# A change to a kernel

A Trainium2 kernel in raw Bass. Each change is traced through the code before it is run; then its result is given, and at the end why.

## The inputs

The reference program's inputs, by name, type and shape:

~~~text
x: float32 [8, 128, 128]
ctx_1024: float32 [8, 128, 128]
g_xattn: float32 [1]
g_ffn: float32 [1]
L0_xattn_Wq: float32 [128, 128]
L0_xattn_bq: float32 [128]
L0_xattn_Wk: float32 [128, 128]
L0_xattn_bk: float32 [128]
L0_xattn_Wv: float32 [128, 128]
L0_xattn_bv: float32 [128]
L0_xattn_Wo: float32 [128, 128]
L0_xattn_bo: float32 [128]
L0_ffn_gate_w: float32 [16, 128]
L0_ffn_gate_bias: float32 [16]
L0_ffn_w1: float32 [16, 96, 128]
L0_ffn_w2: float32 [16, 128, 96]
L0_ffn_w3: float32 [16, 96, 128]
L0_ffn_ws1: float32 [96, 128]
L0_ffn_ws2: float32 [128, 96]
L0_ffn_ws3: float32 [96, 128]
~~~

## The kernel

This version passes the check below. Parts that the changes do not touch are left out, as marked.

~~~python
from contextlib import ExitStack
import numpy as np
import concourse.bass as bass
from concourse import mybir
F32 = mybir.dt.float32
F32R = mybir.dt.float32r
I32 = mybir.dt.int32
BF16 = mybir.dt.bfloat16
ALU = mybir.AluOpType
ACT = mybir.ActivationFunctionType
AX_X = mybir.AxisListType.X
B, S, D = 8, 128, 128
H = 16
DK = D // H
NT = B * S
NHALF = 2
HB = B // NHALF
HT = NT // NHALF
QT = NT // 4
NQ = NT // QT
QB = QT // S
HP = H // 2
NE, NI, NG = 16, 96, 4
EG = NE // NG
TOP_G, TOP_E = 2, 4
SCALE = 2.5
EPS = 1e-5
PARTS = 3
MPARTS = 2
SLOTS = {"q": (0, 0, 0, 1, 1, 2), "k": (0, 1, 2, 0, 1, 0)}
NS = len(SLOTS["q"])
KROWS = NS * DK
MROWS = KROWS + MPARTS
NBLK = NE * NI // 128 + 1
SENT, MASKED, TAKEN = -3e38, -1e38, 3e38
def rows_of(k):
    return (NE * NI, NE * NI + NI) if k == 0 else ((k - 1) * 128, k * 128)
def flamingo(nc, x, k_pack, ctxT1, w_pack, vectors, w13T, w2T, out):
    with ExitStack() as stack:
        def sb(name, shape, dt=F32):
            return stack.enter_context(nc.sbuf_tensor(name, shape, dt))
        def sem(name):
            return stack.enter_context(nc.semaphore(name))
# ... lines 44 to 51 left out
        x2_sb = sb("x2_sb", [128, B, D])
# ... lines 53 to 57 left out
        tg = sb("tg", [128, 2])
# ... lines 59 to 61 left out
        w2hi, w2lo = sb("w2hi", [128, NBLK, D], F32R), sb("w2lo", [128, NBLK, D], F32R)
        identF, identB = sb("identF", [128, 128]), sb("identB", [128, 128], BF16)
        rest = sb("rest", [128, 2, QT])
        part = {"q": sb("qpart", [128, 2, NS, QT], BF16), "k": sb("kpart", [128, 2, NS, QT], BF16)}
        QS = [sb(f"QS{h}", [128, HP, 2, HT], BF16) for h in range(NHALF)]
        KS = [sb(f"KS{h}", [128, HP, HT], BF16) for h in range(NHALF)]
        v_pad = sb("v_pad", [128, B, H, 32])
        PT = sb("PT", [128, 2, H, S])
# ... lines 70 to 72 left out
        OA = sb("OA", [128, 4 * S])
# ... lines 74 to 79 left out
        nt = sb("nt", [128, 3, B])
        x2T = sb("x2T", [128, HT])
        x2hi = [sb(f"x2hi{h}", [128, HT], F32R) for h in range(NHALF)]
        x2lo = [sb(f"x2lo{h}", [128, HT], F32R) for h in range(NHALF)]
        eneg = sb("eneg", [128, HB, NE])
        score = sb("score", [128, HB, NE])
# ... lines 86 to 98 left out
        combpart = sb("combpart", [128, HB, PARTS, NE], BF16)
        combT = [sb(f"combT{h}", [PARTS * NE, HT], BF16) for h in range(NHALF)]
        sel = sb("sel", [PARTS * NE, NE, NI], BF16)
        products = QS[0][:, :, :, :].bitcast(F32).rearrange("p a b c -> p (a b c)")\
            .rearrange("p (i q) -> p i q", q=HT)
        hact, silu = products[:, 0:HBUF, :], products[:, HBUF:HBUF + 2, :]
        su = KS[0][:, :, :].bitcast(F32).rearrange("p a b -> p (a b)")\
            .rearrange("p (i q) -> p i q", q=HT)
        hhi, hlo = sb("hhi", [128, HBUF, HT], F32R), sb("hlo", [128, HBUF, HT], F32R)
        yT = PT[:, 0, 0:HB, :].rearrange("p h q -> p (h q)")
        o_sb = xb_sb
        scr = {t: [nc.dram_tensor(f"scr_{t}{c}", [H * DK, NS * QT], BF16, kind="Internal").ap()
                   for c in range(NQ)] for t in "qk"}
        ps = stack.enter_context(nc.psum_tensor("ps", [128, 8, 512], F32))
# ... lines 113 to 130 left out
        s1_done, max_read = sem("s1_done"), sem("max_read")
        parts_done, mt_done, mt_copied = sem("parts_done"), sem("mt_done"), sem("mt_copied")
        m_in = [sem("m_in0"), sem("m_in1")]
        s2_done, exp_done, pv_done, oa_ready = (sem("s2_done"), sem("exp_done"), sem("pv_done"),
                                                sem("oa_ready"))
        ot_done, on_ready, onT_done, onT_ready = (sem("ot_done"), sem("on_ready"), sem("onT_done"),
                                                  sem("onT_ready"))
        wo_done, x2_done = sem("wo_done"), sem("x2_done")
        x2T_ps, x2T_copied, x2hi_ready, x2lo_ready = (sem("x2T_ps"), sem("x2T_copied"),
                                                      sem("x2hi_ready"), sem("x2lo_ready"))
        logit_done, eneg_ready, comb_ready = sem("logit_done"), sem("eneg_ready"), sem("comb_ready")
        combT_ps, combT_ready = sem("combT_ps"), sem("combT_ready")
        g_done, u_done, c_done = sem("g_done"), sem("u_done"), sem("c_done")
        silu_done, u_read, h_done = sem("silu_done"), sem("u_read"), sem("h_done")
        hhi_done, hlo_done, hy_done = sem("hhi_done"), sem("hlo_done"), sem("hy_done")
        yT_ready, y_ps, out_ready, out_sent = (sem("yT_ready"), sem("y_ps"), sem("out_ready"),
                                               sem("out_sent"))
        block = stack.enter_context(nc.Block())
        S1B, S2B, OB, TB, MB = (0, 6), 2, 4, 5, 7
        YB, TYB = (6, 7), 6
        GB, UB, CB = (0, 2), (1, 3), (4, 5)
        combT_bank = ps[0:PARTS * NE, MB, 0:HT // 2].bitcast(BF16)
        def mT_ps(b):
            return ps[0:2 * MPARTS * HP, TB if b < 3 else OB, S:S + S // 2].bitcast(BF16)
        def bank(n, cols=512):
            return ps[:, n, 0:cols]
        def set_stacks(eng, c):
            cols = slice(QT * (c % 2) // 2, QT * (c % 2) // 2 + QT // 2)
            eng.memset(KS[c // 2][:, :, :].bitcast(F32)[:, :, cols], ONES2).then_inc(stack_set[c], 1)
            eng.memset(QS[c // 2][:, :, :, :].bitcast(F32)[:, :, :, cols], 0.0)\
                .then_inc(stack_set[c], 1)
        def ctxT(first, n):
            if first < QT:
                return k_sb[:, D + 2 + first:D + 2 + first + n]
            return ctx1_sb[:, first - QT:first - QT + n]
        def tok(b):
            return b // HB, slice((b % HB) * S, (b % HB + 1) * S)
        def routed(s):
            return s - s // NBLK
        def wait_u_read(eng, s):
            if s >= 0 and s % NBLK:
                eng.wait_ge(u_read, routed(s))
            elif s >= 0:
                eng.wait_ge(h_done, s + 1)
        PROJ = [(t, c) for c in range(NQ) for t in "kq"]
        PROJ_BANK = {("k", 0): 0, ("q", 0): 1, ("k", 1): 4, ("q", 1): 5, ("k", 2): 3, ("q", 2): 4}
        MID, LOW = {"q": (3, 4), "k": (1, 4)}, {"q": 5, "k": 2}
        def proj_ps(t, c):
            cols = slice(QT * (c == 3), QT * (c == 3) + QT)
            return ps[:, PROJ_BANK[t, min(c, 2)], cols]
        def gather(eng, n):
            t, c = PROJ[n]
            cols = slice(QT * (c % 2), QT * (c % 2) + QT)
            eng.wait_ge(scr_out[t][c], 16)
            eng.wait_ge(stack_set[c], 2)
            for ph in range(2):
                src = scr[t][c][HP * DK * ph:HP * DK * (ph + 1), :]
                rows = slice(64 * ph, 64 * ph + KROWS)
                eng.dma_start(QS[c // 2][rows, :, ph, cols] if t == "q" else KS[c // 2][rows, :, cols],
                              src.rearrange("(h d) (s t) -> (d s) h t", d=DK, s=NS)
                              ).then_inc(stacked[t][c], 16)
        @block.sync
        def _(sp):
            sp.dma_start(x_sb[:, 0:QB, :], x[0:QB].rearrange("b s d -> s b d")).then_inc(x0_in, 16)
            sp.dma_start(k_sb[:, :], k_pack).then_inc(kp_in, 16)
            sp.dma_start(x_sb[:, QB:B, :], x[QB:B].rearrange("b s d -> s b d")).then_inc(x1_in, 16)
            sp.dma_start(ctx1_sb[:, :], ctxT1).then_inc(ctx1_in, 16)
            def spread(n):
                t, c = PROJ[n]
                if n < SPLIT_BY_DVE:
                    sp.wait_ge(slots_ready, n + 1)
                else:
                    sp.wait_ge(low_ready, n - SPLIT_BY_DVE + 1)
                sp.wait_ge(first_copied, n + 1)
                sp.dma_start(scr[t][c], part[t][:, c % 2, :, :].rearrange("p s t -> p (s t)"))\
                    .then_inc(scr_out[t][c], 16)
            spread(0)
            spread(1)
            gather(sp, 0)
            spread(2)
            gather(sp, 1)
            spread(3)
            gather(sp, 2)
            gather(sp, 3)
            spread(4)
            spread(5)
            for b in range(B):
                h, ts = tok(b)
                sp.wait_ge(mt_copied, b + 1)
                for ph in range(2):
                    n = MPARTS * HP
                    sp.dma_start(QS[h][64 * ph + KROWS:64 * ph + MROWS, :, ph, ts],
                                 mT_sb[n * ph:n * ph + n, b % 2, :]).then_inc(m_in[b % 2], 16)
                if b == 0:
                    spread(6)
                    spread(7)
            for h in range(NHALF):
                sp.wait_ge(out_ready, h + 1)
                sp.dma_start(out[HB * h:HB * h + HB].rearrange("b s d -> s b d"),
                             o_sb[:, HB * h:HB * h + HB, :]).then_inc(out_sent, 16)
            sp.wait_ge(out_sent, 16 * NHALF)
        @block.gpsimd
        def _(pool):
            steps = [0]
            def step(ins):
                steps[0] += 1
                ins.then_inc(pool_step, 1)
                pool.wait_ge(pool_step, steps[0])
            step(pool.memset(identF[:, :], 0.0))
            pool.affine_select(out=identF[:, :], in_=identF[:, :], compare_op=ALU.not_equal, fill=1.0,
                               base=0, pattern=[[-1, 128]], channel_multiplier=1).then_inc(ident_ready, 1)
            pool.wait_ge(ident_ready, 1)
            pool.tensor_copy(identB[:, :], identF[:, :]).then_inc(bident_ready, 1)
            set_stacks(pool, 1)
            step(pool.memset(v_pad[:, :, :, :], 0.0))
            pool.memset(v_pad[:, :, :, DK:DK + 1], 1.0).then_inc(vpad_ready, 1)
            pool.wait_ge(ln_ready, 1)
            for b in range(2 * QB, B):
                pool.tensor_scalar(xn_sb[:, b, :], x_sb[:, b, :], mv[:, b, 0:1], nt[:, 1, b:b + 1],
                                   ALU.subtract, ALU.mult).then_inc(xn_rest_ready, 1)
            for c in range(2, NQ):
                set_stacks(pool, c)
            for n in range(SPLIT_BY_DVE, len(PROJ)):
                t, c = PROJ[n]
                pool.wait_ge(mid_ready, n - SPLIT_BY_DVE + 1)
# ... lines 256 to 263 left out
            pool.wait_ge(tanh_ready, 1)
            step(pool.tensor_scalar(bo_sb, bo_sb, tg[:, 0:1], None, ALU.mult))
            pool.wait_ge(x0_in, 16)
            pool.wait_ge(x1_in, 16)
# ... lines 268 to 294 left out
            w2_sb = w_stage[:, :].rearrange("p (k n) -> p k n", n=D)
            pool.tensor_tensor(w2lo[0:NI, 0, :], w2_sb[0:NI, 0, :], w2hi[0:NI, 0, :].bitcast(F32),
                               ALU.subtract)
            pool.tensor_tensor(w2lo[:, 1:NBLK, :], w2_sb[:, 1:NBLK, :],
                               w2hi[:, 1:NBLK, :].bitcast(F32), ALU.subtract).then_inc(wsplit, 1)
            def low_x2(h):
                pool.wait_ge(x2T_copied, h + 1)
                pool.wait_ge(x2hi_ready, h + 1)
                pool.tensor_tensor(x2lo[h][:, :], x2T[:, :], x2hi[h][:, :].bitcast(F32),
                                   ALU.subtract).then_inc(x2lo_ready, 1)
            low_x2(0)
            for s in range(2 * NBLK - 2):
                r = rows_of(s % NBLK)
                n = r[1] - r[0]
                pool.wait_ge(hhi_done, s + 1)
                if s >= HBUF:
                    pool.wait_ge(hy_done, s + 1 - HBUF)
                pool.tensor_tensor(hlo[0:n, s % HBUF, :], hact[0:n, s % HBUF, :],
                                   hhi[0:n, s % HBUF, :].bitcast(F32), ALU.subtract).then_inc(hlo_done, 1)
                if s == X2T_AT - 1:
                    low_x2(1)
        @block.scalar
        def _(act):
# ... lines 318 to 320 left out
            def first_part(n):
                t, c = PROJ[n]
                act.wait_ge(kproj if t == "k" else qproj, min(c, 2) + 1)
                if c >= 2:
                    act.wait_ge(scr_out[t][c - 2], 16)
                if c == 3:
                    act.wait_ge(rest_ready, n - 1)
                act.activation(part[t][:, c % 2, 0, :], proj_ps(t, c), ACT.Identity,
                               bias=bk_sb if t == "k" else bq_sb).then_inc(proj_moved, 1)
            def copy_first_part(n):
                t, c = PROJ[n]
                to = slice(1, 3) if t == "q" else slice(3, 6, 2)
                act.wait_ge(proj_moved, n + 1)
                act.activation(part[t][:, c % 2, to, :],
                               part[t][:, c % 2, 0:1, :].broadcast_to([128, 2, QT]),
                               ACT.Copy).then_inc(first_copied, 1)
            def second_part(n):
                t, c = PROJ[n]
                one, other = MID[t]
                act.wait_ge(rest_ready, n + 1)
                act.activation(part[t][:, c % 2, one:other + 1:other - one, :],
                               rest[:, n % 2, :].unsqueeze(1).broadcast_to([128, 2, QT]),
                               ACT.Copy).then_inc(mid_ready, 1)
            def guess_rstd(n, cols):
                act.wait_ge(var_ready, n + 1)
                act.activation(lnv[:, cols], nt[:, 0, cols], ACT.Ln).then_inc(rstd_guess, 1)
                act.wait_ge(rstd_guess, 2 * n + 1)
                act.activation(rstd[:, cols], lnv[:, cols], ACT.Exp, scale=-0.5).then_inc(rstd_guess, 1)
            def move_xnT(n):
                cols = XN_COLS[n]
                act.wait_ge(xnT_ps, n + 1)
                act.activation(xnT[:, cols], bank(2 + n % 2, cols.stop - cols.start),
                               ACT.Copy).then_inc(xnT_ready, 1)
            guess_rstd(0, slice(0, QB))
            act.dma_start(w_stage[:, 0:NE * NI + NI], w13T[:, 0, :]).then_inc(w1_in, 16)
# ... lines 356 to 373 left out
            def high_weights(i, part_no):
                if i < 2:
                    act.wait_ge((w1_in, w3_in)[i], 16)
                    half = (NE * NI + NI) // 2
                    cols = slice(half * part_no, half * part_no + half)
                    ins = act.activation(w13hi[:, i, cols], w_stage[:, cols], ACT.Copy)
                elif part_no == 0:
                    act.wait_ge(w2_in, 32)
                    act.activation(w2hi[0:NI, 0, :], w_stage[0:NI, 0:D], ACT.Copy)
                    ins = act.activation(w2hi[:, 1:7, :].rearrange("p k n -> p (k n)"),
                                         w_stage[:, D:7 * D], ACT.Copy)
                else:
                    ins = act.activation(w2hi[:, 7:NBLK, :].rearrange("p k n -> p (k n)"),
                                         w_stage[:, 7 * D:NBLK * D], ACT.Copy)
                ins.then_inc(whi_ready, 1)
            def move_maxima(b):
                act.wait_ge(mt_done, b + 1)
                if b >= 2:
                    act.wait_ge(m_in[b % 2], 32 * (b // 2))
                act.activation(mT_sb[:, b % 2, :], mT_ps(b), ACT.Copy).then_inc(mt_copied, 1)
            def exponentials(b, c):
                act.wait_ge(s2_done, 2 * b + c + 1)
                if b >= 2 and c == 0:
                    act.wait_ge(pv_done, b - 1)
                act.activation(PT[:, b % 2, :, :].rearrange("k (p h) q -> k h p q", p=2)
                               [:, 4 * c:4 * c + 4, :, :],
                               ps[:, S2B:S2B + 2, :].rearrange("k n (h p q) -> k n h p q", h=2, p=2)
                               .rearrange("k n h p q -> k (n h) p q"), ACT.Exp, scale=DK ** -0.5).then_inc(exp_done, 1)
            def move_values(b):
                act.wait_ge(pv_done, b + 1)
                if b:
                    act.wait_ge(ot_done, b)
                act.activation(OA[:, :], bank(OB), ACT.Copy).then_inc(oa_ready, 1)
            def move_onT(b):
                act.wait_ge(onT_done, b + 1)
                act.wait_ge(mt_done, min(b + 4, B))
                if b:
                    act.wait_ge(wo_done, b)
                act.activation(onT[:, :], bank(OB, S), ACT.Copy).then_inc(onT_ready, 1)
            def move_x2T(h):
                act.wait_ge(x2T_ps, h + 1)
                if h:
                    act.wait_ge(x2lo_ready, h)
                    act.wait_ge(logit_done, h)
                act.activation(x2T[:, :], bank(MB), ACT.Copy).then_inc(x2T_copied, 1)
                act.activation(x2hi[h][:, :], bank(MB), ACT.Copy).then_inc(x2hi_ready, 1)
            def sigmoid_exp(h):
                act.wait_ge(logit_done, h + 1)
                act.activation(eneg[:, :, :], ps[:, MB, 0:HB * NE].rearrange("p (t e) -> p t e", e=NE),
                               ACT.Exp, scale=-1.0).then_inc(eneg_ready, 1)
            def move_combT(h):
                act.wait_ge(combT_ps, h + 1)
                act.activation(combT[h][:, :], combT_bank, ACT.Copy).then_inc(combT_ready, 1)
            def silus(s):
                r = rows_of(s % NBLK)
                n = r[1] - r[0]
                act.wait_ge(g_done, s + 1)
                wait_u_read(act, s - 2)
                act.activation(silu[0:n, s % 2, :], ps[0:n, GB[s % 2], :],
                               ACT.Silu).then_inc(silu_done, 1)
            def high_h(s):
                r = rows_of(s % NBLK)
                n = r[1] - r[0]
                act.wait_ge(h_done, s + 1)
                if s >= HBUF:
                    act.wait_ge(hy_done, s + 1 - HBUF)
                act.activation(hhi[0:n, s % HBUF, :], hact[0:n, s % HBUF, :], ACT.Copy).then_inc(hhi_done, 1)
            def move_yT(h):
                act.wait_ge(hy_done, NBLK * (h + 1))
                if h:
                    act.wait_ge(y_ps, h)
                act.activation(yT[:, :], bank(YB[h]), ACT.Copy).then_inc(yT_ready, 1)
            for i in range(B):
                if i >= 4:
                    move_onT(i - 4)
                if i:
                    move_maxima(i - 1)
                if i == 1:
                    second_part(6)
                    second_part(7)
                    act.wait_ge(vec_in, 16)
                    act.activation(tg[:, :], gates, ACT.Tanh).then_inc(tanh_ready, 1)
                    act.preload_act_table_set("natural_log_exp_and_others")
                    high_weights(0, 0)
                    high_weights(0, 1)
                if i >= 2:
                    exponentials(i - 2, 0)
# ... lines 461 to 469 left out
                if i == 2:
                    for n in range(4, len(PROJ)):
                        gather(act, n)
            move_onT(B - 4)
            move_maxima(B - 1)
            exponentials(B - 2, 0)
            guess_rstd(2, slice(0, HB))
            move_values(B - 3)
            exponentials(B - 2, 1)
# ... lines 479 to 487 left out
            move_onT(B - 1)
            silus(1)
            high_h(0)
            for s in range(2, EARLY):
                silus(s)
                if s == EARLY - 2:
                    move_combT(0)
            for s in range(EARLY, 2 * NBLK):
                if s == EARLY:
                    for early in range(1, EARLY - 2):
                        high_h(early)
                silus(s)
                if s == X2T_AT:
                    move_x2T(1)
                high_h(s - 2)
                if s == LOGITS_AT:
                    sigmoid_exp(1)
                if s == COMBT_AT:
                    move_combT(1)
                if s == NBLK + DOWN_LAG + 1:
                    move_yT(0)
            high_h(2 * NBLK - 2)
            high_h(2 * NBLK - 1)
            move_yT(1)
        @block.vector
        def _(dve):
            steps = [0]
            def step(ins):
                steps[0] += 1
                ins.then_inc(dve_step, 1)
                dve.wait_ge(dve_step, steps[0])
            def mark(ins):
                steps[0] += 1
                ins.then_inc(dve_step, 1)
            set_stacks(dve, 0)
            def ln_stats(src, b):
                return dve.bn_stats(stats[:, b, :], src[:, b, :])
            def ln_variance(cols):
                for b in range(cols.start, cols.stop):
                    ins = dve.bn_aggr(mv[:, b, :], stats[:, b, :])
                step(ins)
                dve.tensor_scalar(nt[:, 0, cols], mv[:, cols, 1], EPS, None, ALU.add).then_inc(var_ready, 1)
            def newton_step(to, r, cols):
                step(dve.tensor_tensor(nt[:, 2, cols], r, r, ALU.mult))
                step(dve.scalar_tensor_tensor(nt[:, 2, cols], nt[:, 2, cols], -0.5, nt[:, 0, cols],
                                              ALU.mult, ALU.mult))
                step(dve.scalar_tensor_tensor(to, nt[:, 2, cols], 1.5, r, ALU.add, ALU.mult))
            def ln_refine(n, cols, for_pool=None):
                dve.wait_ge(rstd_guess, 2 * n + 2)
                newton_step(nt[:, 1, cols], rstd[:, cols], cols)
                if for_pool:
                    dve.tensor_copy(nt[:, 2, cols], nt[:, 1, cols]).then_inc(for_pool, 1)
            def ln_apply(src, cols):
                for b in range(cols.start, cols.stop):
                    dve.tensor_scalar(xn_sb[:, b, :], src[:, b, :], mv[:, b, 0:1], nt[:, 1, b:b + 1],
                                      ALU.subtract, ALU.mult).then_inc(xn_ready, 1)
# ... lines 544 to 560 left out
            def move_v(n):
                dve.wait_ge(vproj, n + 1)
                dve.tensor_tensor(
                    v_pad[:, HB * n:HB * n + HB, :, 0:DK],
                    bank((TB, OB)[n]).rearrange("p (b h d) -> p b h d", b=HB, d=DK),
                    bv_sb.rearrange("p (h d) -> p h d", d=DK).unsqueeze(1)
                    .broadcast_to([128, HB, H, DK]), ALU.add).then_inc(v_ready, 1)
            lo4, hi4 = slice(0, HB), slice(HB, B)
            def ln_all_stats(cols):
                for b in range(cols.start, cols.stop):
                    ins = ln_stats(x_sb, b)
                step(ins)
                ln_variance(cols)
            dve.wait_ge(x0_in, 16)
            ln_all_stats(slice(0, QB))
            ln_refine(0, slice(0, QB))
            ln_apply(x_sb, slice(0, QB))
            dve.wait_ge(x1_in, 16)
# ... lines 579 to 587 left out
            def maxima(b, c):
                dve.wait_ge(s1_done, 2 * b + c + 1)
                if b and c == 0:
                    dve.wait_ge(parts_done, b)
                dve.tensor_reduce(negmax[:, :, 4 * c:4 * c + 4],
                                  ps[:, S1B[c]:S1B[c] + 2, :].rearrange("q p (h k) -> q p h k", k=S),
                                  AX_X, ALU.max, negate=True).then_inc(max_read, 1)
            def maxima_parts(b):
                dve.wait_ge(max_read, 2 * b + 2)
                if b:
                    dve.wait_ge(mt_done, b)
                mark(dve.tensor_copy(maxpart[:, :, 0, :], negmax[:, :, :]))
                if b >= 4:
                    dve.wait_ge(x2_done, b - 3)
                    mark(ln_stats(x2_sb, b - 4))
                dve.wait_ge(dve_step, steps[0] - (b >= 4))
                dve.tensor_tensor(maxpart[:, :, 1, :], negmax[:, :, :], maxpart[:, :, 0, :],
                                  ALU.subtract).then_inc(parts_done, 1)
            def normalize(b):
                o = bank(TB).rearrange("q (h r) -> q h r", r=32)
                dve.wait_ge(ot_done, b + 1)
                if b:
                    dve.wait_ge(on_ready, b)
                step(dve.reciprocal(rden[:, :], o[:, :, DK]))
                if b:
                    dve.wait_ge(onT_done, b)
                dve.tensor_tensor(on_sb[:, :, :], o[:, :, 0:DK],
                                  rden[:, :].unsqueeze(2).broadcast_to([128, H, DK]),
                                  ALU.mult).then_inc(on_ready, 1)
            def residual(b):
                dve.wait_ge(wo_done, b + 1)
                if b == 0:
                    dve.wait_ge(xb_ready, 1)
                dve.scalar_tensor_tensor(x2_sb[:, b, :], bank(TB, D), tg[:, 0:1], xb_sb[:, b, :],
                                         ALU.mult, ALU.add).then_inc(x2_done, 1)
            def route_scores(h):
                dve.wait_ge(eneg_ready, h + 1)
                step(dve.tensor_scalar(eneg[:, :, :], eneg[:, :, :], 1.0, None, ALU.add))
                step(dve.reciprocal(score[:, :, :], eneg[:, :, :]))
                step(dve.tensor_tensor(biased[:, :, :], score[:, :, :],
                                       gb_sb.unsqueeze(1).broadcast_to([128, HB, NE]), ALU.add))
                by_group = biased[:, :, :].rearrange("p t (g e) -> p (t g) e", e=EG)
                dve.tensor_tensor(pairs[:, 0, :, :], by_group[:, :, 0:2], by_group[:, :, 2:4], ALU.max)
                step(dve.tensor_tensor(pairs[:, 1, :, :], by_group[:, :, 0:2], by_group[:, :, 2:4],
                                       ALU.min))
                dve.tensor_tensor(gtop[:, 0, :], pairs[:, 0, :, 0], pairs[:, 0, :, 1], ALU.max)
                dve.tensor_tensor(gtop[:, 1, :], pairs[:, 0, :, 0], pairs[:, 0, :, 1], ALU.min)
                step(dve.tensor_tensor(gtop[:, 2, :], pairs[:, 1, :, 0], pairs[:, 1, :, 1], ALU.max))
                step(dve.tensor_tensor(gtop[:, 3, :], gtop[:, 1, :], gtop[:, 2, :], ALU.max))
                step(dve.tensor_tensor(gtop[:, 4, :], gtop[:, 0, :], gtop[:, 3, :], ALU.add))
            def route_groups():
                gs = gtop[:, 4, :].rearrange("p (t g) -> p t g", g=NG)
                other = gs.unsqueeze(2).broadcast_to([128, HB, NG, NG])
                own = gs.unsqueeze(3).broadcast_to([128, HB, NG, NG])
                dve.tensor_tensor(gcmp[:, 0, :, :, :], other, own, ALU.is_gt)
                step(dve.tensor_tensor(gcmp[:, 1, :, :, :], other, own, ALU.is_equal))
                step(dve.tensor_tensor(gcmp[:, 1, :, :, :], gcmp[:, 1, :, :, :], tri[:, :, :, :], ALU.mult))
                step(dve.tensor_tensor(gcmp[:, 0, :, :, :], gcmp[:, 0, :, :, :], gcmp[:, 1, :, :, :],
                                       ALU.add))
                step(dve.tensor_reduce(gpen[:, 0, :],
                                       gcmp[:, 0, :, :, :].rearrange("p t g o -> p (t g) o"),
                                       AX_X, ALU.add))
                step(dve.tensor_scalar(gpen[:, 1, :], gpen[:, 0, :], TOP_G - 0.5, MASKED,
                                       ALU.is_ge, ALU.mult))
                step(dve.tensor_tensor(
                    masked[:, :, 0:NE].rearrange("p t (g e) -> p t g e", e=EG),
                    biased[:, :, :].rearrange("p t (g e) -> p t g e", e=EG),
                    gpen[:, 1, :].rearrange("p (t g) -> p t g", g=NG).unsqueeze(3)
                    .broadcast_to([128, HB, NG, EG]), ALU.add))
            def route_top():
                for t in range(HB):
                    ins = dve.max(top8[:, t, :], masked[:, t, :])
                step(ins)
                step(dve.memset(top8[:, :, TOP_E:8], SENT))
                for t in range(HB):
                    ins = dve.match_replace(taken[:, t, :], top8[:, t, :], masked[:, t, :], TAKEN)
                step(ins)
            def route_sums():
                step(dve.scalar_tensor_tensor(wsel[:, :, :], taken[:, :, 0:NE], TAKEN / 2,
                                              score[:, :, :], ALU.is_ge, ALU.mult))
                step(dve.tensor_reduce(wsum[:, 0, :], wsel[:, :, :], AX_X, ALU.add))
            def route_weights():
                step(dve.tensor_scalar(wsum[:, 1, :], wsum[:, 0, :], 1e-20, None, ALU.add))
                step(dve.reciprocal(wsum[:, 2, :], wsum[:, 1, :]))
                step(dve.scalar_tensor_tensor(comb[:, :, :], wsel[:, :, :], SCALE,
                                              wsum[:, 2, :].unsqueeze(2).broadcast_to([128, HB, NE]),
                                              ALU.mult, ALU.mult))
            def route_parts(h):
                if h:
                    dve.wait_ge(combT_ps, h)
                step(dve.tensor_copy(combpart[:, :, 0, :], comb[:, :, :]))
                step(dve.tensor_tensor(combrest[:, :, :], comb[:, :, :], combpart[:, :, 0, :],
                                       ALU.subtract))
                step(dve.tensor_copy(combpart[:, :, 1, :], combrest[:, :, :]))
                dve.tensor_tensor(combpart[:, :, 2, :], combrest[:, :, :], combpart[:, :, 1, :],
                                  ALU.subtract).then_inc(comb_ready, 1)
            def times_u(s):
                if s % NBLK:
                    dve.wait_ge(silu_done, s + 1)
                    dve.wait_ge(u_done, s + 1)
                    if s >= 4:
                        dve.wait_ge(h_done, s - 3)
                    dve.tensor_tensor(su[:, s % 4, :], silu[:, s % 2, :], ps[:, UB[s % 2], :],
                                      ALU.mult).then_inc(u_read, 1)
            def times_weight(s):
                if s >= HBUF:
                    dve.wait_ge(hlo_done, s + 1 - HBUF)
                    dve.wait_ge(hhi_done, s + 1 - HBUF)
                if s % NBLK == 0:
                    dve.wait_ge(silu_done, s + 1)
                    dve.wait_ge(u_done, s + 1)
                    dve.tensor_tensor(hact[0:NI, s % HBUF, :], silu[0:NI, s % 2, :],
                                      ps[0:NI, UB[s % 2], :], ALU.mult).then_inc(h_done, 1)
                else:
                    dve.wait_ge(u_read, routed(s))
                    dve.wait_ge(c_done, routed(s))
                    dve.tensor_tensor(hact[:, s % HBUF, :], su[:, s % 4, :], ps[:, CB[s % 2], :],
                                      ALU.mult).then_inc(h_done, 1)
            def finish(h):
                dve.wait_ge(y_ps, h + 1)
                dve.scalar_tensor_tensor(o_sb[:, HB * h:HB * h + HB, :].rearrange("p b d -> p (b d)"),
                                         bank(TYB), tg[:, 1:2],
                                         x2_sb[:, HB * h:HB * h + HB, :].rearrange("p b d -> p (b d)"),
                                         ALU.mult, ALU.add).then_inc(out_ready, 1)
            for i in range(B):
                if i >= 4:
                    normalize(i - 4)
                maxima(i, 0)
                maxima(i, 1)
                if i >= 4:
                    residual(i - 4)
                maxima_parts(i)
                if i == HB + 3:
                    dve.wait_ge(dve_step, steps[0])
                    ln_variance(lo4)
                if i == 2:
                    move_v(1)
                if i == 0:
# ... lines 726 to 733 left out
            ln_refine(2, lo4)
            dve.wait_ge(xnT_ps, len(XN_COLS))
            ln_apply(x2_sb, lo4)
            normalize(B - 3)
            residual(B - 3)
            dve.wait_ge(consts, 2)
            route_scores(0)
            normalize(B - 2)
            route_groups()
            residual(B - 2)
            route_top()
            normalize(B - 1)
            times_weight(0)
            times_u(1)
            route_sums()
# ... lines 749 to 754 left out
            for b in range(HB, B):
                mark(ln_stats(x2_sb, b))
            times_weight(1)
            dve.wait_ge(dve_step, steps[0])
            ln_variance(hi4)
            root = (nt[:, 1, hi4], rstd[:, hi4])
            dve.wait_ge(var_ready, 4)
            mark(dve.tensor_scalar(root[1].bitcast(I32), nt[:, 0, hi4].bitcast(I32),
                                   -0.5, RSQRT_BITS, ALU.mult, ALU.add))
            for s in range(EARLY - 1, 2 * NBLK):
                times_u(s)
                if s == EARLY - 1:
                    times_weight(s - 2)
                if s != NBLK + 1:
                    times_weight(s - 1)
                if s == NBLK:
                    times_weight(s)
                if s == EARLY:
                    dve.wait_ge(dve_step, steps[0])
                    newton_step(root[0], root[1], hi4)
                    newton_step(root[1], root[0], hi4)
                    newton_step(root[0], root[1], hi4)
                if s == EARLY + 1:
                    ln_apply(x2_sb, hi4)
                if s == LOGITS_AT:
                    route_scores(1)
                if s == LOGITS_AT + 1:
                    route_groups()
                if s == LOGITS_AT + 2:
                    route_top()
                if s == LOGITS_AT + 3:
                    route_sums()
                    route_weights()
                if s == LOGITS_AT + 4:
                    route_parts(1)
                if s == NBLK + DOWN_LAG + 3:
                    finish(0)
            times_weight(2 * NBLK - 1)
            for s in range(2 * NBLK - 2, 2 * NBLK):
                dve.wait_ge(hhi_done, s + 1)
                dve.wait_ge(hlo_done, s)
                dve.wait_ge(hy_done, s + 1 - HBUF)
                dve.tensor_tensor(hlo[:, s % HBUF, :], hact[:, s % HBUF, :],
                                  hhi[:, s % HBUF, :].bitcast(F32), ALU.subtract).then_inc(hlo_done, 1)
            finish(1)
        @block.tensor
        def _(pe):
            def matmul(o, lhsT, rhs, start=True, stop=True):
                return pe.matmul(o, lhsT, rhs, start=start, stop=stop)
            def project_v(n):
                pe.wait_ge(rest_ready, (4, len(PROJ))[n])
                for b in range(HB * n, HB * n + HB):
                    ins = matmul(ps[:, (TB, OB)[n], (b % HB) * D:(b % HB + 1) * D], ctxT(b * S, S), wv_sb)
                ins.then_inc(vproj, 1)
            def transpose_xn(n):
                cols = XN_COLS[n]
                if n == 2:
                    pe.wait_ge(xnT_ready, 1)
                for b in range(cols.start // S, cols.stop // S):
                    if b < 2 * QB:
                        pe.wait_ge(xn_ready, b + 1)
                    else:
                        pe.wait_ge(xn_rest_ready, b - 2 * QB + 1)
                    at = b * S - cols.start
                    ins = pe.transpose(ps[:, 2 + n % 2, at:at + S], xn_sb[:, b, :], identF[:, :])
                ins.then_inc(xnT_ps, 1)
            def project_k(n):
                cols = XN_COLS[n]
                if n == 1:
                    pe.wait_ge(ctx1_in, 16)
                if n == 2:
                    pe.wait_ge(xnT_ready, 2)
                matmul(bank(PROJ_BANK["k", n], cols.stop - cols.start), wk_sb,
                       ctxT(cols.start, cols.stop - cols.start)).then_inc(kproj, 1)
            def project_q(n):
                cols = XN_COLS[n]
                pe.wait_ge(xnT_ready, n + 1)
                if n == 2:
                    pe.wait_ge(rest_ready, 3)
                matmul(bank(PROJ_BANK["q", n], cols.stop - cols.start), wq_sb,
                       xnT[:, cols]).then_inc(qproj, 1)
            pe.wait_ge(kp_in, 16)
# ... lines 837 to 846 left out
            def scores(b, c):
                n = 2 * b + c
                h, ts = tok(b)
                if c == 0 and b % QB == 0:
                    pe.wait_ge(stacked["k"][b // QB], 32)
                    pe.wait_ge(stacked["q"][b // QB], 32)
                if n >= 2:
                    pe.wait_ge(max_read, n - 1)
                for i in range(4):
                    for ph in range(2):
                        hp = 4 * c + i
                        ins = matmul(ps[:, S1B[c] + ph, i * S:(i + 1) * S], QS[h][:, hp, ph, ts],
                                     KS[h][:, hp, ts])
                ins.then_inc(s1_done, 1)
# ... lines 861 to 874 left out
            def transpose_maxima(b):
                pe.wait_ge(parts_done, b + 1)
                if b == 0:
                    pe.wait_ge(bident_ready, 1)
                    pe.wait_ge(v_ready, 1)
                else:
                    pe.wait_ge(mt_copied, b)
                if b >= 3:
                    pe.wait_ge(oa_ready, b - 2)
                pe.transpose(mT_ps(b), maxpart[:, :, :, :].rearrange("q p r h -> q (p r h)"),
                             identB[:, :]).then_inc(mt_done, 1)
# ... lines 886 to 898 left out
            def transpose_values(b):
                pe.wait_ge(oa_ready, b + 1)
                if b:
                    pe.wait_ge(x2_done, b)
                else:
                    pe.wait_ge(mt_copied, 3)
                for g in range(4):
                    ins = pe.transpose(ps[:, TB, g * S:(g + 1) * S], OA[:, g * S:(g + 1) * S],
                                       identF[:, :])
                ins.then_inc(ot_done, 1)
            def transpose_normalized(b):
                pe.wait_ge(on_ready, b + 1)
                pe.transpose(bank(OB, S), on_sb[:, :, :].rearrange("q h d -> q (h d)"),
                             identF[:, :]).then_inc(onT_done, 1)
            def project_out(b):
                pe.wait_ge(onT_ready, b + 1)
                pe.wait_ge(on_ready, b + 1)
                matmul(bank(TB, D), onT[:, :], wo_sb).then_inc(wo_done, 1)
            def transpose_x2(h):
                if h:
                    pe.wait_ge(combT_ready, h)
                else:
                    pe.wait_ge(max_read, 2 * B)
                for b in range(HB * h, HB * h + HB):
                    pe.wait_ge(xn_ready, 2 * QB + b + 1)
                    ins = pe.transpose(ps[:, MB, (b % HB) * S:(b % HB + 1) * S], xn_sb[:, b, :],
                                       identF[:, :])
                ins.then_inc(x2T_ps, 1)
            def logits(h):
                pe.wait_ge(x2T_copied, h + 1)
                pe.wait_ge(x2hi_ready, h + 1)
                for t in range(HB):
                    ins = matmul(ps[:, MB, t * NE:(t + 1) * NE], x2T[:, t * S:(t + 1) * S], gw_sb)
                ins.then_inc(logit_done, 1)
            def transpose_comb(h):
                pe.wait_ge(comb_ready, h + 1)
                for t in range(HB):
                    ins = pe.transpose(combT_bank[:, t * S:(t + 1) * S],
                                       combpart[:, t, :, :].rearrange("p r e -> p (r e)"), identB[:, :])
                ins.then_inc(combT_ps, 1)
            def split_product(o, whi, wlo, hi, lo, start=True, stop=True):
                matmul(o, whi, hi, start=start, stop=False)
                matmul(o, whi, lo, start=False, stop=False)
                return matmul(o, wlo, hi, start=False, stop=stop)
            def up_g(s):
                h, k = divmod(s, NBLK)
                r = rows_of(k)
                n = r[1] - r[0]
                cols = slice(*r)
                if k == 0:
                    pe.wait_ge(x2lo_ready, h + 1)
# ... lines 950 to 954 left out
                if s >= 2:
                    pe.wait_ge(silu_done, s - 1)
                split_product(ps[0:n, GB[s % 2], :], w13hi[:, 0, cols], w13lo[:, 0, cols],
                              x2hi[h][:, :], x2lo[h][:, :]).then_inc(g_done, 1)
            def up_u(s):
                h, k = divmod(s, NBLK)
                r = rows_of(k)
                n = r[1] - r[0]
                cols = slice(*r)
                wait_u_read(pe, s - 2)
                split_product(ps[0:n, UB[s % 2], :], w13hi[:, 1, cols], w13lo[:, 1, cols],
                              x2hi[h][:, :], x2lo[h][:, :]).then_inc(u_done, 1)
            def up(s):
                up_g(s)
                up_u(s)
            def weights(s):
                h, k = divmod(s, NBLK)
                cols = slice(*rows_of(k))
                if k:
                    if k == 1:
                        pe.wait_ge(combT_ready, h + 1)
                    if s == 1:
                        pe.wait_ge(sel_ready, 1)
                    if s == 1:
                        pe.wait_ge(x2_done, B)
                    if s == 2:
                        pe.wait_ge(onT_ready, B)
                    if s >= 2:
                        pe.wait_ge(h_done, s - 1)
                    matmul(ps[:, CB[s % 2], :], sel[:, :, :].rearrange("p e i -> p (e i)")[:, cols],
                           combT[h][:, :]).then_inc(c_done, 1)
            def down(s):
                h, k = divmod(s, NBLK)
                r = rows_of(k)
                n = r[1] - r[0]
                pe.wait_ge(hhi_done, s + 1)
                pe.wait_ge(hlo_done, s + 1)
                if s == 0:
                    pe.wait_ge(wsplit, 3)
                if s == NBLK:
                    pe.wait_ge(combT_ready, NHALF)
                split_product(bank(YB[h]), w2hi[0:n, k, :], w2lo[0:n, k, :], hhi[0:n, s % HBUF, :],
                              hlo[0:n, s % HBUF, :], start=(k == 0), stop=(k == NBLK - 1)).then_inc(hy_done, 1)
            def transpose_y(h):
                pe.wait_ge(yT_ready, h + 1)
                if h:
                    pe.wait_ge(out_ready, h)
                for t in range(HB):
                    ins = pe.transpose(ps[:, TYB, t * D:(t + 1) * D], yT[:, t * S:(t + 1) * S],
                                       identF[:, :])
                ins.then_inc(y_ps, 1)
            scores(0, 0)
            for i in range(B):
                if i and i < 4:
                    transpose_maxima(i - 1)
                scores(i, 1)
                if i >= 4:
                    transpose_normalized(i - 4)
                    transpose_maxima(i - 1)
                if i == 0:
                    project_q(2)
                    project_v(0)
                if i >= 2:
                    scores_less_max(i - 2, 0)
                if i == 2:
# ... lines 1020 to 1063 left out
            for s in range(EARLY, 2 * NBLK + DOWN_LAG):
                if s < 2 * NBLK:
                    up_g(s)
                    if s == X2T_AT:
                        transpose_x2(1)
                    if s == LOGITS_AT:
                        logits(1)
                    if s == COMBT_AT:
                        transpose_comb(1)
                    up_u(s)
                if s <= EARLY + 1:
                    weights(s - 2)
                elif s < 2 * NBLK:
                    weights(s - 1)
                if s == 2 * NBLK - 1:
                    weights(s)
                if s > EARLY:
                    down(s - DOWN_LAG - (s == EARLY + 1))
                if s == EARLY + 1:
                    weights(s - 1)
                    down(s - DOWN_LAG)
                if s == NBLK + DOWN_LAG + 2:
                    transpose_y(0)
            transpose_y(1)
ONES2 = float(np.array([0x3F803F80], np.uint32).view(np.float32)[0])
RSQRT_BITS = float(0x5F3759DF)
XN_COLS = (slice(0, QT), slice(QT, 2 * QT), slice(2 * QT, NT))
SPLIT_BY_DVE = 4
DOWN_LAG = 4
HBUF = 4
X2T_AT, LOGITS_AT, COMBT_AT = 8, 9, 15
EARLY = 5
def kernel(x, ctx_1024, g_xattn, g_ffn, L0_xattn_Wq, L0_xattn_bq, L0_xattn_Wk, L0_xattn_bk,
           L0_xattn_Wv, L0_xattn_bv, L0_xattn_Wo, L0_xattn_bo, L0_ffn_gate_w, L0_ffn_gate_bias,
           L0_ffn_w1, L0_ffn_w2, L0_ffn_w3, L0_ffn_ws1, L0_ffn_ws2, L0_ffn_ws3):
    import concourse.bacc as bacc
    from concourse.bass_utils import run_bass_kernel_spmd
    def column(a):
        return np.asarray(a).reshape(D, 1)
    def side_by_side(*arrays):
        return np.ascontiguousarray(np.concatenate([np.asarray(a) for a in arrays], -1))
    def features_first(w, shared):
        return np.concatenate([np.asarray(w).reshape(NE * NI, D), np.asarray(shared)], 0).T
    ctxT = np.asarray(ctx_1024).reshape(NT, D).T
# ... lines 1108 to 1119 left out
    }
    nc = bacc.Bacc("TRN2", target_bir_lowering=False, num_devices=1)
    args = [nc.dram_tensor(f"in_{n}", a.shape, mybir.dt.from_np(a.dtype), kind="ExternalInput").ap()
            for n, a in arrays.items()]
    out = nc.dram_tensor("out", (B, S, D), F32, kind="ExternalOutput").ap()
# ... lines 1125 to 1128 left out
~~~

## The check

Each version is built for the chip and then run in the instruction-level simulator with its race detector on. The run must end, and the outputs must be finite and agree with the reference within bounds. A version can fail by a data race, a semaphore race, a deadlock, NaN or inf, wrong values, a read of memory that it has not written, or a refusal by the build. The simulator fills memory that was never written with NaN and refuses most reads of bytes that still belong to an earlier tile.

## Change 1, to the kernel above

~~~diff
--- before.py
+++ after.py
@@ -147,7 +147,7 @@
                                                sem("out_sent"))
         block = stack.enter_context(nc.Block())
         S1B, S2B, OB, TB, MB = (0, 6), 2, 4, 5, 7
-        YB, TYB = (6, 7), 6
+        YB, TYB = (6, 7), (6, 6, 7)
         GB, UB, CB = (0, 2), (1, 3), (4, 5)
         combT_bank = ps[0:PARTS * NE, MB, 0:HT // 2].bitcast(BF16)
         def mT_ps(b):
@@ -189,6 +189,10 @@
                 eng.dma_start(QS[c // 2][rows, :, ph, cols] if t == "q" else KS[c // 2][rows, :, cols],
                               src.rearrange("(h d) (s t) -> (d s) h t", d=DK, s=NS)
                               ).then_inc(stacked[t][c], 16)
+        def send_out(eng, n):
+            batches = slice(OUT_BATCHES[n].start, OUT_BATCHES[n].stop)
+            eng.dma_start(out[batches].rearrange("b s d -> s b d"),
+                          o_sb[:, batches, :]).then_inc(out_sent, 16)
         @block.sync
         def _(sp):
             sp.dma_start(x_sb[:, 0:QB, :], x[0:QB].rearrange("b s d -> s b d")).then_inc(x0_in, 16)
@@ -224,11 +228,10 @@
                 if b == 0:
                     spread(6)
                     spread(7)
-            for h in range(NHALF):
-                sp.wait_ge(out_ready, h + 1)
-                sp.dma_start(out[HB * h:HB * h + HB].rearrange("b s d -> s b d"),
-                             o_sb[:, HB * h:HB * h + HB, :]).then_inc(out_sent, 16)
-            sp.wait_ge(out_sent, 16 * NHALF)
+            for n in range(2):
+                sp.wait_ge(out_ready, n + 1)
+                send_out(sp, n)
+            sp.wait_ge(out_sent, 16 * len(OUT_BATCHES))
         @block.gpsimd
         def _(pool):
             steps = [0]
@@ -438,11 +441,14 @@
                 if s >= HBUF:
                     act.wait_ge(hy_done, s + 1 - HBUF)
                 act.activation(hhi[0:n, s % HBUF, :], hact[0:n, s % HBUF, :], ACT.Copy).then_inc(hhi_done, 1)
-            def move_yT(h):
+            def move_yT(n):
+                batches = OUT_BATCHES[n]
+                h = batches.start // HB
+                cols = slice((batches.start - HB * h) * S, (batches.stop - HB * h) * S)
                 act.wait_ge(hy_done, NBLK * (h + 1))
                 if h:
-                    act.wait_ge(y_ps, h)
-                act.activation(yT[:, :], bank(YB[h]), ACT.Copy).then_inc(yT_ready, 1)
+                    act.wait_ge(y_ps, 1)
+                act.activation(yT[:, cols], ps[:, YB[h], cols], ACT.Copy).then_inc(yT_ready, 1)
             for i in range(B):
                 if i >= 4:
                     move_onT(i - 4)
@@ -500,7 +506,7 @@
                 if s == X2T_AT:
                     move_x2T(1)
                 high_h(s - 2)
-                if s == LOGITS_AT:
+                if s == LOGITS_AT - 1:
                     sigmoid_exp(1)
                 if s == COMBT_AT:
                     move_combT(1)
@@ -509,6 +515,9 @@
             high_h(2 * NBLK - 2)
             high_h(2 * NBLK - 1)
             move_yT(1)
+            move_yT(2)
+            act.wait_ge(out_ready, 3)
+            send_out(act, 2)
         @block.vector
         def _(dve):
             steps = [0]
@@ -703,11 +712,12 @@
                     dve.wait_ge(c_done, routed(s))
                     dve.tensor_tensor(hact[:, s % HBUF, :], su[:, s % 4, :], ps[:, CB[s % 2], :],
                                       ALU.mult).then_inc(h_done, 1)
-            def finish(h):
-                dve.wait_ge(y_ps, h + 1)
-                dve.scalar_tensor_tensor(o_sb[:, HB * h:HB * h + HB, :].rearrange("p b d -> p (b d)"),
-                                         bank(TYB), tg[:, 1:2],
-                                         x2_sb[:, HB * h:HB * h + HB, :].rearrange("p b d -> p (b d)"),
+            def finish(n):
+                batches = slice(OUT_BATCHES[n].start, OUT_BATCHES[n].stop)
+                dve.wait_ge(y_ps, n + 1)
+                dve.scalar_tensor_tensor(o_sb[:, batches, :].rearrange("p b d -> p (b d)"),
+                                         bank(TYB[n], len(OUT_BATCHES[n]) * D), tg[:, 1:2],
+                                         x2_sb[:, batches, :].rearrange("p b d -> p (b d)"),
                                          ALU.mult, ALU.add).then_inc(out_ready, 1)
             for i in range(B):
                 if i >= 4:
@@ -767,8 +777,6 @@
                     times_weight(s - 2)
                 if s != NBLK + 1:
                     times_weight(s - 1)
-                if s == NBLK:
-                    times_weight(s)
                 if s == EARLY:
                     dve.wait_ge(dve_step, steps[0])
                     newton_step(root[0], root[1], hi4)
@@ -776,17 +784,19 @@
                     newton_step(root[0], root[1], hi4)
                 if s == EARLY + 1:
                     ln_apply(x2_sb, hi4)
+                if s == LOGITS_AT - 1:
+                    route_scores(1)
                 if s == LOGITS_AT:
-                    route_scores(1)
+                    route_groups()
                 if s == LOGITS_AT + 1:
-                    route_groups()
+                    route_top()
                 if s == LOGITS_AT + 2:
-                    route_top()
-                if s == LOGITS_AT + 3:
                     route_sums()
                     route_weights()
-                if s == LOGITS_AT + 4:
+                if s == LOGITS_AT + 3:
                     route_parts(1)
+                if s == NBLK:
+                    times_weight(s)
                 if s == NBLK + DOWN_LAG + 3:
                     finish(0)
             times_weight(2 * NBLK - 1)
@@ -797,6 +807,7 @@
                 dve.tensor_tensor(hlo[:, s % HBUF, :], hact[:, s % HBUF, :],
                                   hhi[:, s % HBUF, :].bitcast(F32), ALU.subtract).then_inc(hlo_done, 1)
             finish(1)
+            finish(2)
         @block.tensor
         def _(pe):
             def matmul(o, lhsT, rhs, start=True, stop=True):
@@ -987,21 +998,21 @@
                 h, k = divmod(s, NBLK)
                 r = rows_of(k)
                 n = r[1] - r[0]
-                pe.wait_ge(hhi_done, s + 1)
-                pe.wait_ge(hlo_done, s + 1)
                 if s == 0:
                     pe.wait_ge(wsplit, 3)
                 if s == NBLK:
                     pe.wait_ge(combT_ready, NHALF)
-                split_product(bank(YB[h]), w2hi[0:n, k, :], w2lo[0:n, k, :], hhi[0:n, s % HBUF, :],
-                              hlo[0:n, s % HBUF, :], start=(k == 0), stop=(k == NBLK - 1)).then_inc(hy_done, 1)
-            def transpose_y(h):
-                pe.wait_ge(yT_ready, h + 1)
-                if h:
-                    pe.wait_ge(out_ready, h)
-                for t in range(HB):
-                    ins = pe.transpose(ps[:, TYB, t * D:(t + 1) * D], yT[:, t * S:(t + 1) * S],
-                                       identF[:, :])
+                pe.wait_ge(hhi_done, s + 1)
+                matmul(bank(YB[h]), w2hi[0:n, k, :], hhi[0:n, s % HBUF, :], start=(k == 0), stop=False)
+                matmul(bank(YB[h]), w2lo[0:n, k, :], hhi[0:n, s % HBUF, :], start=False, stop=False)
+                pe.wait_ge(hlo_done, s + 1)
+                matmul(bank(YB[h]), w2hi[0:n, k, :], hlo[0:n, s % HBUF, :], start=False,
+                       stop=(k == NBLK - 1)).then_inc(hy_done, 1)
+            def transpose_y(n):
+                pe.wait_ge(yT_ready, n + 1)
+                for t, b in enumerate(OUT_BATCHES[n]):
+                    ins = pe.transpose(ps[:, TYB[n], t * D:(t + 1) * D],
+                                       yT[:, (b % HB) * S:(b % HB + 1) * S], identF[:, :])
                 ins.then_inc(y_ps, 1)
             scores(0, 0)
             for i in range(B):
@@ -1084,11 +1095,14 @@
                     down(s - DOWN_LAG)
                 if s == NBLK + DOWN_LAG + 2:
                     transpose_y(0)
+            pe.wait_ge(out_ready, 1)
             transpose_y(1)
+            transpose_y(2)
 ONES2 = float(np.array([0x3F803F80], np.uint32).view(np.float32)[0])
 RSQRT_BITS = float(0x5F3759DF)
 XN_COLS = (slice(0, QT), slice(QT, 2 * QT), slice(2 * QT, NT))
 SPLIT_BY_DVE = 4
+OUT_BATCHES = (range(0, HB), range(HB, HB + QB), range(HB + QB, B))
 DOWN_LAG = 4
 HBUF = 4
 X2T_AT, LOGITS_AT, COMBT_AT = 8, 9, 15
~~~

### Trace

**Step 1. Hunks in order.**
- `TYB` becomes `(6, 6, 7)`: the final transposes use PSUM bank 6, 6, then 7.
- `send_out` stores the batches of one `OUT_BATCHES` entry and adds 16 to `out_sent`.
- SP sends pieces 0 and 1 and waits for `16 * 3 = 48`.
- `move_yT(n)` copies a column range of bank `YB[h]` to the same columns of `yT`.
- ACT's `sigmoid_exp(1)` moves from loop trip 9 to trip 8.
- ACT ends with `move_yT(2)`, `wait_ge(out_ready, 3)` and `send_out(act, 2)`.
- DVE's `finish(n)` works on one piece of batches.
- DVE's second routing moves one trip earlier; `times_weight(13)` moves later within trip 13; `finish(2)` is added.
- PE's `down` is reordered to hi·hi, lo·hi, hi·lo, with the `hlo_done` wait just before the last.
- `transpose_y(n)` works per piece, its `out_ready` wait hoisted to the end of the loop; `transpose_y(2)` is added.
- `OUT_BATCHES` is a new module-level constant.

**Step 2. The numbers of the pieces.** S=128, HB=4, QT=256, QB=2, NBLK=16*96/128+1=13. `OUT_BATCHES` is batches 0..3, 4..5, 6..7.
`move_yT(0)`: h=0, cols 0:512. `move_yT(1)`: h=1, cols 0:256. `move_yT(2)`: h=6//4=1, cols 256:512. In `transpose_y(2)`, b=6,7 gives `(b % HB) * S` = 256 and 384, the columns just copied; t=0,1 gives output columns 0:256. `finish(2)` reads `bank(7, 2*128)` with `o_sb[:, 6:8, :]` flattened to [128, 256], matching `x2_sb`. All shapes agree, and `finish` has one PSUM tensor input. The constant is read when the function is called, after the module is loaded.

**Step 3. Does the new use of bank 7 destroy y of half 1?** `down(13..25)` accumulates there. `move_yT(1)` and `(2)` both wait `hy_done >= 26`, so the group is complete. `transpose_y(2)` writes bank 7 columns 0:256. Those columns were read by `move_yT(1)`, and columns 256:512 by `move_yT(2)`; `pe.wait_ge(yT_ready, 3)` follows both. So neither data loss nor a same-bank collision of ACT and PE occurs. The Trainium skill's PSUM page makes the bank × quadrant the unit that must be kept apart, disjoint columns notwithstanding, so `transpose_y(1)` matters too: it writes bank 6 while ACT may be reading bank 7, different banks.

**Step 4. Bank 6 between piece 0 and piece 1.** `finish(0)` reads bank 6 and increments `out_ready` to 1. PE executes `pe.wait_ge(out_ready, 1)` before `transpose_y(1)`. Then `finish(1)` waits `y_ps >= 2` and reads bank 6 while PE may write bank 7 for piece 2. `finish(2)` waits `y_ps >= 3`. No pair shares a bank without a wait.

**Step 5. Is `yT` overwritten while being read?** `move_yT(1)` waits `y_ps >= 1`, which the last transpose of piece 0 raises; PE matmuls complete in program order, so all four reads are over. `move_yT(2)` follows it on ACT and needs the same value. It writes `yT` 256:512 while `transpose_y(1)` reads 0:256: disjoint bytes. Each transpose waits for its own `yT_ready` count of 1, 2, 3.

**Step 6. Stores.** SP waits `out_ready` 1 and 2, ACT waits 3; only DVE increments it. Three DMAs add 16 each, and the only wait on `out_sent` is 48, the full sum, so no partial mixture of two queues can meet it. The DRAM destinations 0:4, 4:6, 6:8 are disjoint. ACT has nothing after its send, and SP waits for its completion.

**Step 7. Can `sigmoid_exp(1)` at ACT trip 8 deadlock?** ACT trip 8: `silus(8)`, `move_x2T(1)`, `high_h(6)`, then a wait for `logit_done >= 2`. PE raises that in its trip 9, after `up_g(9)`. What PE needs before it:
- trip 8 `up_g(8)`: `silu_done >= 7`; `transpose_x2(1)`: `xn_ready` up to 12, from `ln_apply(x2_sb, hi4)` in DVE trip 6, and `combT_ready >= 1`.
- `up_u(8)`: `wait_u_read(6)`, so `u_read >= 6`, from DVE trip 6.
- `weights(7)`: `h_done >= 6`, from `times_weight(5)` in DVE trip 6.
- `down(4)`: `hhi_done >= 5` from ACT trip 6, and `hlo_done >= 5` from Pool after that.
- `up_g(9)`: `silu_done >= 8`, given by `silus(7)`.
- `logits(1)`: `x2T_copied` and `x2hi_ready` at 2, both issued by ACT before it blocks.

Nothing depends on ACT trip 9. Pool can wait at its s=7 for `high_h(7)`, which comes in ACT trip 9; its `low_x2(1)` is needed only by `up_g(13)`. This wait resolves after the exponential.

**Step 8. DVE's side of the same cycle.** Trip 8: `times_u(8)` needs `silu_done >= 9` and `u_done >= 9`; both precede the blocking points of ACT and PE. `times_weight(7)` needs `c_done >= 7`, from PE `weights(7)` in trip 8, `hlo_done >= 4` and `hhi_done >= 4`. Then `route_scores(1)` waits `eneg_ready >= 2`. PE's path to `logits(1)` needed only `h_done >= 6`, `u_read >= 6` and `xn_ready` up to 12 from DVE, all from DVE trip 6 or before, so DVE can be parked there safely. Afterwards `up_u(9)` needs `u_read >= 7`, already reached.

**Step 9. Buffers of the earlier routing.** `eneg` is rewritten by ACT at trip 8; could DVE still read it for half 0? `route_scores(0)` precedes `times_weight(0)` in DVE's stream, its reads carry completed `step` waits, and ACT has waited for later `h_done` values. `score`, `biased`, `taken` and `comb` are DVE-only in the printed lines, ordered by `step`. `route_parts(1)` at trip 12 waits `combT_ps >= 1` before rewriting `combpart`. `transpose_comb(1)` at PE trip 15 waits `comb_ready >= 2`; it overwrites logits in bank 7 that ACT read before `eneg_ready` rose to 2.

**Step 10. `times_weight(13)`.** At trip 13 none of the routing conditions 8..12 holds, so the move puts nothing in front of it. Trip 14 still skips `times_weight(s - 1)`. `up_u(15)` needs `h_done >= 14`, raised in DVE trip 13. Order of `h_done` is unchanged: 12, 13, 14.

**Step 11. The reordered `down`.** The first matmul carries `start=(k == 0)`, the last carries `stop`. All three terms remain; `w2lo` is guarded by `wait_ge(wsplit, 3)` at s=0, and `hlo` by its own wait before use. Are slots released early? `hy_done` sits on the last matmul, after every read of `hhi` and `hlo`, and `high_h`, Pool and DVE wait on it. For s=13, `combT_ready >= 2` is waited before the first write to bank 7. For s=0, bank 6 was last read by the maxima, covered by `wait_ge(max_read, 2 * B)` in `transpose_x2(0)`. At the end, DVE produces `hlo` 24 and 25 needing `hy_done` 21 and 22, earlier downs; no cycle.

**Step 12. Weighing.** `scores_less_max`, `split` and `values` are left out and `up_g` is partly left out, as is the early PE loop with `down(0)`; none of the printed parts conflicts with the moves. No fault was found. The riskiest new access is the write of bank 7 by `transpose_y(2)`, which `pe.wait_ge(yT_ready, n + 1)` with n=2 closes; next is the earlier wait in `sigmoid_exp(1)`, which step 7 shows to be satisfiable. The forecast is a pass.

Verdict before the run: it passes the check (chance of passing: 93 in 100).

### Result

The version passed the check.

## Why change 1 passed

A near version failed with a data race:

~~~text
PsumBankConflict: PSUM bank conflict (core 0): Activation READ(ps) and the earlier DVE READ(ps) both use PSUM bank 7, partitions 0-31, and nothing orders them: the earlier instruction is DVE instruction #272 and engine Activation is only synchronized with DVE instructions through #271.
Prior Instruction I-1304 : DVE TensorCopy wait:S[hy_done]>=26 out=[dt.float32@PT_set+256:[[4096, 128], [1, 256]]] in=[dt.float32@ps_set+3840:[[4096, 128], [1, 256]]]  update:S[yT_rest_ready]++1
[cut]
~~~

From that version to this one (the hunks that bear on the fault; 2 others are left out):

~~~diff
--- before.py
+++ after.py
@@ -144,6 +144,6 @@
         silu_done, u_read, h_done = sem("silu_done"), sem("u_read"), sem("h_done")
         hhi_done, hlo_done, hy_done = sem("hhi_done"), sem("hlo_done"), sem("hy_done")
-        yT_ready, yT_rest_ready, y_ps, out_ready, out_sent = (
-            sem("yT_ready"), sem("yT_rest_ready"), sem("y_ps"), sem("out_ready"), sem("out_sent"))
+        yT_ready, y_ps, out_ready, out_sent = (sem("yT_ready"), sem("y_ps"), sem("out_ready"),
+                                               sem("out_sent"))
         block = stack.enter_context(nc.Block())
         S1B, S2B, OB, TB, MB = (0, 6), 2, 4, 5, 7
@@ -442,10 +442,12 @@
                     act.wait_ge(hy_done, s + 1 - HBUF)
                 act.activation(hhi[0:n, s % HBUF, :], hact[0:n, s % HBUF, :], ACT.Copy).then_inc(hhi_done, 1)
-            def move_yT(h):
+            def move_yT(n):
+                batches = OUT_BATCHES[n]
+                h = batches.start // HB
+                cols = slice((batches.start - HB * h) * S, (batches.stop - HB * h) * S)
                 act.wait_ge(hy_done, NBLK * (h + 1))
-                n = (HT, HT // 2)[h]
                 if h:
-                    act.wait_ge(y_ps, h)
-                act.activation(yT[:, 0:n], bank(YB[h], n), ACT.Copy).then_inc(yT_ready, 1)
+                    act.wait_ge(y_ps, 1)
+                act.activation(yT[:, cols], ps[:, YB[h], cols], ACT.Copy).then_inc(yT_ready, 1)
             for i in range(B):
                 if i >= 4:
@@ -514,4 +516,5 @@
             high_h(2 * NBLK - 1)
             move_yT(1)
+            move_yT(2)
             act.wait_ge(out_ready, 3)
             send_out(act, 2)
@@ -804,6 +807,4 @@
                 dve.tensor_tensor(hlo[:, s % HBUF, :], hact[:, s % HBUF, :],
                                   hhi[:, s % HBUF, :].bitcast(F32), ALU.subtract).then_inc(hlo_done, 1)
-            dve.wait_ge(hy_done, NHALF * NBLK)
-            dve.tensor_copy(yT[:, HT // 2:HT], ps[:, YB[1], HT // 2:HT]).then_inc(yT_rest_ready, 1)
             finish(1)
             finish(2)
@@ -1009,4 +1010,5 @@
                        stop=(k == NBLK - 1)).then_inc(hy_done, 1)
             def transpose_y(n):
+                pe.wait_ge(yT_ready, n + 1)
                 for t, b in enumerate(OUT_BATCHES[n]):
                     ins = pe.transpose(ps[:, TYB[n], t * D:(t + 1) * D],
@@ -1093,10 +1095,7 @@
                     down(s - DOWN_LAG)
                 if s == NBLK + DOWN_LAG + 2:
-                    pe.wait_ge(yT_ready, 1)
                     transpose_y(0)
-            pe.wait_ge(yT_ready, 2)
             pe.wait_ge(out_ready, 1)
             transpose_y(1)
-            pe.wait_ge(yT_rest_ready, 1)
             transpose_y(2)
 ONES2 = float(np.array([0x3F803F80], np.uint32).view(np.float32)[0])
~~~

The easiest break is the last evacuation of bank 7, which holds y of half 1. In the near version ACT's `move_yT(1)` read columns 0:256 after `hy_done` 26. DVE's `tensor_copy` of `ps[:, YB[1], HT // 2:HT]` waited for the same count. Its message shows `wait:S[hy_done]>=26` and `ps_set+3840`, which is 7*512+256. Both reads were released together and nothing ordered them, so the checker reported bank 7, READ against READ.

The rule is in the message and the Trainium skill's PSUM page: two engines must not access one bank and quadrant at once. Disjoint columns and a pair of reads are no exception. The page reports `PSUM_COLLISION` and mostly wrong data for such reads on trn2. The near version was not run on a chip.

Here that DVE copy is gone. `move_yT(1)` and `move_yT(2)` both read bank 7 on ACT. PE's rewrite of bank 7 in `transpose_y(2)` sits behind `pe.wait_ge(yT_ready, n + 1)` with n=2, hence a count of 3, after both reads. `finish(2)` reads the bank only after `dve.wait_ge(y_ps, n + 1)`, a count of 3. Bank 6 is reused by `transpose_y(1)` only after `pe.wait_ge(out_ready, 1)`.

The trace in hindsight. The forecast was right. Step 3 decided it: it placed both copies of bank 7 on ACT, required 26 `hy_done` counts, and closed the later PE write with `yT_ready` 3, citing the bank × quadrant rule. It did not name the DVE and ACT read pair that failed in the near version, but its facts exclude it. Steps 7 and 8, recounted, hold: `logits(1)` in PE trip 9 needs nothing from ACT trip 9. Steps 11 and 12 left part of the early PE loop, `down(0)` included, unseen. The pass settles, for the simulator only, the doubt about a hang from the earlier `sigmoid_exp(1)`, and the left-out lines in that run.

To carry over. When the evacuation of one PSUM bank is split into pieces that share a quadrant, check that all pieces are read by one engine or ordered by a wait, even when they are disjoint columns and only reads, and that any rewrite of that bank and quadrant waits for the last piece.
